# Four output staging sets and an earlier per-slot tail in the expert loop, and gate statistics of the last four groups moved ahead of routing

A Trainium2 kernel in raw Bass, reviewed for correctness before it was run.

## The reference

~~~python
import numpy as np
import jax
import jax.numpy as jnp
def _softmax(x, axis=-1):
    return jax.nn.softmax(x, axis=axis)
def _gelu(x):
    return jax.nn.gelu(x, approximate=True)
def _silu(x):
    return jax.nn.silu(x)
def _sigmoid(x):
    return jax.nn.sigmoid(x)
def _layernorm(x, axis=-1, eps=1e-05):
    m = jnp.mean(x, axis=axis, keepdims=True)
    v = jnp.var(x, axis=axis, keepdims=True)
    return (x - m) / jnp.sqrt(v + eps)
def _scatter_add(tgt, idx, src, axis=0):
    return tgt.at[idx].add(src)
def _segment_sum(src, seg, n):
    return jax.ops.segment_sum(src, seg, n)
kernel_name = 'mk_adj_ffn_d1_adj_r2_c386f8'
def setup_inputs(seed: int=0):
    np.random.seed(seed)
    _w = jnp.asarray
    def _rec_inputs():
        import jax
        import jax.numpy as jnp
        _gk = jax.random.key(seed)
        x = -0.0002928 + 1 * jax.random.normal(jax.random.fold_in(_gk, 1), (64, 128, 128), jnp.float32)
        _a = jax.random.bernoulli(jax.random.fold_in(_gk, 2), 0.015625, (64, 128, 128))
        _a = jnp.logical_or(_a, jnp.swapaxes(_a, -1, -2))
        _a = jnp.logical_or(_a, jnp.eye(128, dtype=bool))
        adj = _a.astype(jnp.int32)
        return (x, adj)
    x, adj = _rec_inputs()
    def _L0_gnn_setup():
        import jax, jax.numpy as jnp
        import numpy as np
        OUT = 128
        NUM_LAYERS = 3
        def _gru_cell(inp, h, w_ih, w_hh, b_ih, b_hh):
            gi = inp @ w_ih.T + b_ih
            gh = h @ w_hh.T + b_hh
            i_r, i_z, i_n = jnp.split(gi, 3, axis=-1)
            h_r, h_z, h_n = jnp.split(gh, 3, axis=-1)
            r = jax.nn.sigmoid(i_r + h_r)
            z = jax.nn.sigmoid(i_z + h_z)
            n = jnp.tanh(i_n + r * h_n)
            return (1.0 - z) * n + z * h
        key = jax.random.key(seed)
        ks = jax.random.split(key, 8)
        B, N, D = (32, 256, 128)
        x = jax.random.normal(ks[0], (B, N, D), dtype=jnp.float32)
        adj = jax.random.randint(ks[1], (B, N, N), 0, 2, dtype=jnp.int32)
        s = 1.0 / np.sqrt(OUT)
        weight = jax.random.uniform(ks[2], (NUM_LAYERS, OUT, OUT), jnp.float32, -s, s)
        w_ih = jax.random.uniform(ks[3], (3 * OUT, OUT), jnp.float32, -s, s)
        w_hh = jax.random.uniform(ks[4], (3 * OUT, OUT), jnp.float32, -s, s)
        b_ih = jax.random.uniform(ks[5], (3 * OUT,), jnp.float32, -s, s)
        b_hh = jax.random.uniform(ks[6], (3 * OUT,), jnp.float32, -s, s)
        return {'x': x, 'adj': adj, 'weight': weight, 'w_ih': w_ih, 'w_hh': w_hh, 'b_ih': b_ih, 'b_hh': b_hh}
    _L0_gnn_all = _L0_gnn_setup()
    _L0_gnn_in = {k: v for k, v in _L0_gnn_all.items() if k in ('weight', 'w_ih', 'w_hh', 'b_ih', 'b_hh')}
    del _L0_gnn_all
    def _L0_ffn_setup():
        import jax, jax.numpy as jnp
        import numpy as np
        C = 128
        HID = 512
        E = 8
        TEMP = 1.0
        key = jax.random.key(seed)
        ks = jax.random.split(key, 7)
        x = jax.random.normal(ks[0], (8, 8192, C), dtype=jnp.float32)
        W1 = jax.random.normal(ks[1], (C, HID), dtype=jnp.float32) * 0.02
        b1 = jnp.zeros((HID,), dtype=jnp.float32)
        Wg = jax.random.normal(ks[2], (HID, E), dtype=jnp.float32) * 0.02
        bg = jnp.zeros((E,), dtype=jnp.float32)
        Wd = jax.random.normal(ks[3], (E, HID, C), dtype=jnp.float32) * 0.02
        bd = jnp.zeros((E, C), dtype=jnp.float32)
        return {'x': x, 'W1': W1, 'b1': b1, 'Wg': Wg, 'bg': bg, 'Wd': Wd, 'bd': bd}
    _L0_ffn_all = _L0_ffn_setup()
    _L0_ffn_in = {k: v for k, v in _L0_ffn_all.items() if k in ('W1', 'b1', 'Wg', 'bg', 'Wd', 'bd')}
    del _L0_ffn_all
    return {'x': x, 'adj': adj, 'L0_gnn_weight': _L0_gnn_in['weight'], 'L0_gnn_w_ih': _L0_gnn_in['w_ih'], 'L0_gnn_w_hh': _L0_gnn_in['w_hh'], 'L0_gnn_b_ih': _L0_gnn_in['b_ih'], 'L0_gnn_b_hh': _L0_gnn_in['b_hh'], 'L0_ffn_W1': _L0_ffn_in['W1'], 'L0_ffn_b1': _L0_ffn_in['b1'], 'L0_ffn_Wg': _L0_ffn_in['Wg'], 'L0_ffn_bg': _L0_ffn_in['bg'], 'L0_ffn_Wd': _L0_ffn_in['Wd'], 'L0_ffn_bd': _L0_ffn_in['bd']}
def reference(x, adj, L0_gnn_weight, L0_gnn_w_ih, L0_gnn_w_hh, L0_gnn_b_ih, L0_gnn_b_hh, L0_ffn_W1, L0_ffn_b1, L0_ffn_Wg, L0_ffn_bg, L0_ffn_Wd, L0_ffn_bd):
    import jax
    import jax.numpy as jnp
    def _L0_gnn_ref(x, adj, weight, w_ih, w_hh, b_ih, b_hh):
        import jax, jax.numpy as jnp
        import numpy as np
        OUT = 128
        NUM_LAYERS = 3
        def _gru_cell(inp, h, w_ih, w_hh, b_ih, b_hh):
            gi = inp @ w_ih.T + b_ih
            gh = h @ w_hh.T + b_hh
            i_r, i_z, i_n = jnp.split(gi, 3, axis=-1)
            h_r, h_z, h_n = jnp.split(gh, 3, axis=-1)
            r = jax.nn.sigmoid(i_r + h_r)
            z = jax.nn.sigmoid(i_z + h_z)
            n = jnp.tanh(i_n + r * h_n)
            return (1.0 - z) * n + z * h
        A = (adj != 0).astype(x.dtype)
        h = x
        L = weight.shape[0]
        for i in range(L):
            m = jnp.einsum('bnd,de->bne', h, weight[i])
            aggr = jnp.einsum('bst,bsd->btd', A, m)
            h = _gru_cell(aggr, h, w_ih, w_hh, b_ih, b_hh)
        return h
    def _L0_ffn_ref(x, W1, b1, Wg, bg, Wd, bd):
        import jax, jax.numpy as jnp
        import numpy as np
        C = 128
        HID = 512
        E = 8
        TEMP = 1.0
        orig_shape = x.shape
        xf = x.reshape(-1, orig_shape[-1])
        H = jax.nn.gelu(xf @ W1 + b1, approximate=False)
        probs = jax.nn.softmax((H @ Wg + bg) / TEMP, axis=-1)
        assign = jnp.argmax(probs, axis=-1)
        out = jnp.zeros_like(xf)
        for e in range(Wd.shape[0]):
            y = H @ Wd[e] + bd[e]
            sel = (assign == e)[:, None]
            out = out + jnp.where(sel, probs[:, e:e + 1] * y, 0.0)
        return out.reshape(orig_shape)
    x = x + _L0_gnn_ref(_layernorm(x, axis=-1), adj, L0_gnn_weight, L0_gnn_w_ih, L0_gnn_w_hh, L0_gnn_b_ih, L0_gnn_b_hh)
    x = x + _L0_ffn_ref(_layernorm(x, axis=-1), L0_ffn_W1, L0_ffn_b1, L0_ffn_Wg, L0_ffn_bg, L0_ffn_Wd, L0_ffn_bd)
    return x
_drawn_inputs = setup_inputs
def setup_inputs(seed=0):
    import zlib
    import numpy as np
    out = dict(_drawn_inputs(seed))
    spreads = {'L0_ffn_b1': (0.0, 0.8), 'L0_ffn_bg': (0.0, 0.5), 'L0_ffn_bd': (0.0, 0.681)}
    factors = {'L0_ffn_W1': 5.896, 'L0_ffn_Wg': 5.659, 'L0_ffn_Wd': 7.728}
    for name, (base, spread) in spreads.items():
        noise = np.random.default_rng([zlib.crc32(name.encode()), seed]).standard_normal(out[name].shape)
        drawn = base * np.exp(spread * noise) if base else spread * noise
        out[name] = jnp.asarray(drawn.astype(out[name].dtype))
    for name, factor in factors.items():
        out[name] = (out[name] * factor).astype(out[name].dtype)
    return out
~~~

## The kernel before

This version passed the check below.

Parts that the change does not touch are left out, as marked.

~~~python
import concourse.bass as bass
from concourse import mybir
from contextlib import ExitStack
fp32 = mybir.dt.float32
f32r = mybir.dt.float32r
bf16 = mybir.dt.bfloat16
i32 = mybir.dt.int32
u32 = mybir.dt.uint32
ALU = mybir.AluOpType
ACT = mybir.ActivationFunctionType
AX = mybir.AxisListType
P = 128
GR = 4
NT = GR * P
LAYERS = 3
QUAD = 4
UNITS = QUAD * LAYERS
def build(nc, x, adj, W, w_ih, w_hh, b_ih, b_hh, W1, b1, Wg, bg, Wd, bd, out):
    GRAPHS = x.shape[0]
    GROUPS = GRAPHS // GR
    QUADS = GROUPS // QUAD
    TOK = GRAPHS * P
    HID = W1.shape[1]
    KC = HID // P
    CT = P // KC
    E = Wd.shape[0]
    EPS = 1e-5
    REGION = TOK + P
    ROW = P + 4
    MEAN, RSTD, PROB, TOKEN = P, P + 1, P + 2, P + 3
    SLOTS = (TOK + E * (P - 1)) // P
    SGROUPS = -(-SLOTS // GR)
    FINE = SGROUPS - 3
    RING = 6
    NOBODY = 1 << 20
    EARLY = 8
    ACT_ROWS = 3
    EARLY_SG = (EARLY * GR - E + 1) // GR
    EARLY_SLOTS = EARLY_SG * GR
    LATE_SLOTS = SLOTS - EARLY_SLOTS
    h_out = out.rearrange("a n c -> (a n) c")
    sorted_rows = nc.dram_tensor("sorted_rows", ((E + 1) * REGION, ROW), fp32).ap()
    ctx = ExitStack()
    with ctx:
        def sb(name, shape, dt=fp32):
            return ctx.enter_context(nc.sbuf_tensor(name, shape, dt))
        def sem(name):
            return ctx.enter_context(nc.semaphore(name))
        ident = sb("ident", [P, P])
        half = sb("half", [P, QUAD * GR])
        before = sb("before", [P, P], bf16)
        ones = sb("ones", [P, P], bf16)
# ... lines 53 to 69 left out
        A = sb("A", [P, QUAD, NT], f32r)
# ... lines 71 to 108 left out
        row_tab, wd_tab, bd_tab = (tables[:, k, :] for k in range(3))
        pad_tab = sb("pad_tab", [1, E], i32)
        padrow = sb("padrow", [P, ROW])
        adj_f = adj_i[:, :, :].rearrange("p g n -> p (g n)").bitcast(fp32)
        HT = adj_f[:, 0:2 * KC * NT].rearrange("p (b k n) -> p b k n", b=2, k=KC)
        rows = adj_f[:, 2 * KC * NT:2 * KC * NT + RING * GR * ROW].rearrange(
            "p (b s r) -> p b s r", b=RING, s=GR)
        home = sb("home", [P, SGROUPS, GR], u32)
        yb = r_sb[:, :, :].rearrange("p b (s c) -> p b s c", s=GR)
        yo = cand[:, :, :].rearrange("p b (s c) -> p b s c", s=GR)
        bank = [ctx.enter_context(nc.psum_tensor(f"bank{i}", [P, NT], fp32)) for i in range(8)]
        pR, pZ, pGH, pGI, pAG, pT, pF, pX = bank
        WF = (pGI, pF, pX)
        LG = (pX, pAG)
        TAB = pF[0:1, P:4 * P]
        hh_in, ih_in, wl_in = sem("hh_in"), sem("ih_in"), sem("wl_in")
        ffn_in = sem("ffn_in")
        padded = sem("padded")
        b_in = sem("b_in")
        x_in, adj_in = [sem("x_in"), sem("x_in_odd")], [sem("adj_in"), sem("adj_in_odd")]
        passed = sem("passed")
        blank_ok = sem("blank_ok")
        c_id, c_msk, c_gp, c_dv = sem("c_id"), sem("c_msk"), sem("c_gp"), sem("c_dv")
        hh_tr, ih_tr, wl_tr, wt_sb, wf_ps = (sem(n) for n in ("hh_tr", "ih_tr", "wl_tr", "wt_sb", "wf_ps"))
        whi_done, wlo_done = sem("whi_done"), sem("wlo_done")
        w1_hi_done, w1_lo_done = sem("w1_hi_done"), sem("w1_lo_done")
        hh_ps, r_ps, z_ps, in_ps, ag_ps, t_ps, f_ps = (
# ... lines 136 to 140 left out
        bn_ok, mv_ok, var_ok, rstd_ok, xn_ok, shift_ok = (
            sem(n) for n in ("bn_ok", "mv_ok", "var_ok", "rstd_ok", "xn_ok", "shift_ok"))
        diff_ok, zd_ok, htlo_ok, x0lo_ok, x0lo_first = (
            sem(n) for n in ("diff_ok", "zd_ok", "htlo_ok", "x0lo_ok", "x0lo_first"))
        g_bn, g_mv, g_rstd, g_xn, g_t, g_xhi, g_xlo, g_w1, g_h, g_lg, g_lgT = (
            sem("g_" + n) for n in ("bn", "mv", "rstd", "xn", "t", "xhi", "xlo", "w1", "h", "lg", "lgT"))
        g_dve, g_sh, g_oh, g_th, g_rk, g_prob, g_pos, g_out, g_pdve, g_place, g_base = (
            sem("g_" + n) for n in ("dve", "sh", "oh", "th", "rk", "prob", "pos", "out", "pdve", "place", "base"))
        g_xn_act, g_shift = sem("g_xn_act"), sem("g_shift")
        g_tok, g_nw, g_lg4 = sem("g_tok"), sem("g_nw"), sem("g_lg4")
        g_early, g_late = g_out, sem("g_out_late")
        tb, t_ch, tab_ps, tab_ok, pad_ok = sem("tb"), sem("t_ch"), sem("tab_ps"), sem("tab_ok"), sem("pad_ok")
        t_made, t_ends, t_zero, t_used, t_late = (sem("t_" + n) for n in ("made", "ends", "zero", "used", "late"))
        e_in, e_xn, e_t, e_xhi, e_xlo, e_w1, e_h, e_y, e_yb, e_yo, e_out = (
            sem("e_" + n) for n in ("in", "xn", "t", "xhi", "xlo", "w1", "h", "y", "yb", "yo", "out"))
        e_home = sem("e_home")
        e_out = [e_out, sem("e_out_odd")]
        e_in = [e_in] + [sem(f"e_in{n}") for n in range(1, RING)]
        def hold(eng, s, value):
            if not isinstance(value, int) or value > 0:
                eng.wait_ge(s, value)
        def places(engine, row, sg, top):
            _, found = nc.values_load_multi_w_load_instructions(row[0:1, sg * GR:sg * GR + slots(sg)], engines=(engine,),
                                                                min_val=0, max_val=top)
            return found
        def settle(eng):
            eng.sem_inc(passed, 1)
        UN = UNITS * QUADS
        KINDS = {"all": (0, 1, 2), "first": (0,), "later": (1, 2), "inner": (0, 1), "last": (2,)}
        def layer(u):
            return (u % UNITS) // QUAD
        def exists(u):
            return 0 <= u < UN
        def first(u):
            return exists(u) and layer(u) == 0
        def made(kind, u):
            return sum(1 for v in range(u + 1) if layer(v) in KINDS[kind])
        def group(u):
            return (u // UNITS) * QUAD + u % QUAD
        def graph0(u):
            return group(u) * GR
        def ahead(s):
            return (3, 3, 2, 1, 3) if s < 3 else (9, 8, 5, 2, 2)
        STATS, SCALE, NORMAL, SPLIT, EDGES = range(5)
        EARLY_STATS = GROUPS - QUAD
        GATE_STATS = 3 + UNITS
        def before_gate(g):
            return GATE_STATS + (g // QUAD) * UNITS + (g % QUAD) * 2
        FIRST_STEPS = 3
        STATS_FROM = 3
        RETIRE = (6, 12)
        DVE_LOW = (0, 2)
        ACT_UNITS = 2
        FFN_WEIGHTS = UN - 9
        GATE_ROWS = UN - 7
        def landed(n, ways):
            return (n // ways + 1) * (GR * 16)
        def inside(s, n):
            return 0 <= s < n
        FFN_LOADS = 16 * 6
        def slots(sg):
            return min(GR, SLOTS - sg * GR)
        def cols(sg):
            return slots(sg) * P
        def sent(half):
            return sum(slots(sg) for sg in range(SGROUPS) if sg % 2 == half)
        block = ctx.enter_context(nc.Block())
        @block.sync
        def _(sp):
            xv = x.rearrange("g n c -> n g c")
            av = adj.rearrange("g s t -> s g t")
            def load_x(g):
                sp.dma_start(xres[:, g * GR:(g + 1) * GR, :], xv[:, g * GR:(g + 1) * GR, :]).then_inc(x_in[g % 2], 16)
            def load_adj(g):
                sp.dma_start(adj_i[:, g * GR:(g + 1) * GR, :], av[:, g * GR:(g + 1) * GR, :]).then_inc(adj_in[g % 2], 16)
            load_x(0)
            sp.dma_start(wraw[:, 3:6, :], w_hh.rearrange("(g p) e -> p g e", p=P)).then_inc(hh_in, 16)
            load_adj(0)
            for g in range(1, GROUPS):
                if g >= 2:
                    sp.wait_ge(x_in[g % 2], g // 2 * 16)
                    sp.wait_ge(adj_in[g % 2], g // 2 * 16)
                load_x(g)
                load_adj(g)
            sp.dma_start(w1raw[:], W1[:, :]).then_inc(ffn_in, 16)
            sp.dma_start(wd_sb[:].rearrange("p (e k c) -> p e k c", e=E, k=KC),
                         Wd.rearrange("e (k p) c -> p e k c", p=P)).then_inc(ffn_in, 16)
            sp.wait_ge(padded, 1)
            sp.dma_start(wg_sb[:, :, 0:E], Wg.rearrange("(k p) e -> p k e", p=P)).then_inc(ffn_in, 16)
            sp.dma_start(b1c[:], b1.rearrange("(k p) -> p k", p=P), allow_slow_non_contiguous=True).then_inc(ffn_in, 16)
            sp.dma_start(bd_bc[:], bd.rearrange("e c -> (e c)").partition_broadcast(P)).then_inc(ffn_in, 16)
            sp.dma_start(bg_bc[:], bg.partition_broadcast(P)).then_inc(ffn_in, 16)
            sp.wait_ge(c_gp, 8)
            sp.dma_start(sorted_rows[E * REGION:E * REGION + P, :], padrow[:]).then_inc(pad_ok, 16)
            def load_rows(sg):
                start = places(mybir.EngineType.SP, row_tab, sg, E * REGION)
                if sg >= RING:
                    sp.wait_ge(e_yo, (sg - RING + 1) * GR)
                for j in range(slots(sg)):
                    sp.dma_start(rows[:, sg % RING, j, :], sorted_rows[bass.ds(start[j], P), :]).then_inc(
                        e_in[sg % RING], 16)
            sp.wait_ge(tab_ok, 1)
            sp.wait_ge(g_early, EARLY * GR * 16)
            for sg in range(RING):
                load_rows(sg)
            sp.wait_ge(t_ends, 1)
            for e in range(E):
                end = sp.value_load(pad_tab[0:1, e:e + 1], min_val=e * REGION, max_val=e * REGION + TOK)
                sp.dma_start(sorted_rows[bass.ds(end, P), :], padrow[:]).then_inc(pad_ok, 16)
            for sg in range(RING, EARLY_SG):
                load_rows(sg)
            sp.wait_ge(tab_ok, 2)
            sp.wait_ge(g_late, (GROUPS - EARLY) * GR * 16)
            sp.wait_ge(pad_ok, (E + 1) * 16)
            for sg in range(EARLY_SG, SGROUPS):
                load_rows(sg)
            sp.wait_ge(e_out[0], sent(0) * 16)
            sp.wait_ge(e_out[1], sent(1) * 16)
        @block.gpsimd
        def _(pool):
            nc.gpsimd.memset(ident[:], 0.0).then_inc(c_id, 1)
            nc.gpsimd.memset(ones[:], 1.0).then_inc(c_msk, 1)
            nc.gpsimd.memset(wg_sb[:], 0.0).then_inc(padded, 1)
            nc.gpsimd.memset(oh[:, :, GR, :], 0.0).then_inc(c_msk, 1)
            pool.wait_ge(c_id, 1)
            nc.gpsimd.affine_select(out=ident[:], in_=ident[:], compare_op=ALU.not_equal, fill=1.0, base=0,
                                    pattern=[[-1, P]], channel_multiplier=1).then_inc(c_id, 1)
            pool.wait_ge(c_msk, 2)
            nc.gpsimd.affine_select(out=before[:], in_=ones[:], compare_op=ALU.is_gt, fill=0.0, base=0,
                                    pattern=[[1, P]], channel_multiplier=-1).then_inc(c_msk, 1)
            nc.gpsimd.memset(half[:], -0.5).then_inc(c_gp, 1)
            nc.gpsimd.iota(ids[:], [[P, GRAPHS]], base=0, channel_multiplier=1).then_inc(c_gp, 1)
            nc.gpsimd.iota(iot[:], [[0, GR], [-1, E]], base=E, channel_multiplier=0).then_inc(c_gp, 1)
# ... lines 274 to 284 left out
            def old_state(u):
                g, b = u % QUAD, u % 2
                hold(pool, n_ok, made("all", u))
                nc.gpsimd.tensor_tensor(diff[:, b, :], hT[:, g, :], n_sb[:, b, :], ALU.subtract).then_inc(diff_ok, 1)
                hold(pool, diff_ok, made("all", u))
                nc.gpsimd.tensor_tensor(diff[:, b, :], z_sb[:, g, :], diff[:, b, :], ALU.mult).then_inc(zd_ok, 1)
# ... lines 291 to 318 left out
            def row_scale(u):
                var = mv[:, u % QUAD, :, 1]
                hold(pool, mv_ok, made("first", u))
                nc.gpsimd.tensor_scalar(var, var, EPS, None, ALU.add).then_inc(var_ok, 1)
                if u >= ACT_UNITS:
                    nc.gpsimd.tensor_scalar(shift_by[:, u % QUAD, :], mv[:, u % QUAD, :, 0], -1.0, None,
                                            ALU.mult).then_inc(shift_ok, 1)
                hold(pool, var_ok, made("first", u))
                nc.gpsimd.tensor_tensor(var, var, half[:, 0:GR], ALU.pow).then_inc(rstd_ok, 1)
                if u >= ACT_UNITS:
                    pool.wait_ge(shift_ok, 2 * (made("first", u) - ACT_UNITS) - 1)
# ... lines 330 to 332 left out
            def row_scales(batch):
                var = xrow[:, batch * QUAD * GR:(batch + 1) * QUAD * GR, RSTD]
                pool.wait_ge(g_mv, (batch + 1) * QUAD)
                nc.gpsimd.tensor_scalar(var, var, EPS, None, ALU.add).then_inc(g_nw, 1)
                pool.wait_ge(g_nw, batch + 1)
                nc.gpsimd.tensor_tensor(var, var, half[:], ALU.pow).then_inc(g_rstd, 1)
                which = slice(batch * QUAD * GR, (batch + 1) * QUAD * GR)
                nc.gpsimd.tensor_scalar(gshift[:, which], xrow[:, which, MEAN], -1.0, None, ALU.mult).then_inc(g_shift, 1)
                pool.wait_ge(g_rstd, batch + 1)
                pool.wait_ge(g_shift, 2 * batch + 1)
                nc.gpsimd.tensor_tensor(gshift[:, which], gshift[:, which], var, ALU.mult).then_inc(g_shift, 1)
            def gate_step(s):
                g = s - 3
                if s == STATS_FROM + QUAD:
                    row_scales(QUADS - 1)
                if inside(g, GROUPS):
                    if g == 0:
                        pool.wait_ge(g_tok, 1)
                    pool.wait_ge(g_prob, g + 1)
                    pool.wait_ge(g_pos, g + 1)
                    settle(pool)
                    for j in range(GR):
                        nc.gpsimd.indirect_dma_start(
                            out=sorted_rows, out_offset=bass.IndirectOffsetOnAxis(ap=pos[:, g, j:j + 1], axis=0),
                            in_=xrow[:, g * GR + j, :], in_offset=None).then_inc(g_early if g < EARLY else g_late, 16)
            def step(s):
                if inside(s - 1, SGROUPS):
                    b = (s - 1) % 2
                    pool.wait_ge(e_home, s)
                    for j in range(slots(s - 1)):
                        pool.wait_ge(e_yo, (s - 1) * GR + j + 1)
                        settle(pool)
                        nc.gpsimd.indirect_dma_start(
                            out=h_out, out_offset=bass.IndirectOffsetOnAxis(
                                ap=home[:, s - 1, j:j + 1], axis=0),
                            in_=yo[:, b, j, :], in_offset=None, bounds_check=TOK - 1, oob_is_err=False).then_inc(e_out[b], 16)
            row_scale(0)
            row_scale(1)
            for s in range(FIRST_STEPS):
                first_step(s)
            for s in range(FIRST_STEPS, UN + 1):
                step_gnn(s)
            for s in range(3, GROUPS + 3):
                gate_step(s)
            for s in range(1, SGROUPS + 1):
                step(s)
                if s in RETIRE:
                    nc.gpsimd.drain()
        @block.tensor
        def _(pe):
# ... lines 383 to 404 left out
            def neighbours(u):
                if layer(u) == 0:
# ... lines 407 to 410 left out
                    else:
                        pe.wait_ge(x0lo_ok, made("first", u) - sum(v < u for v in DVE_LOW))
                else:
                    hold(pe, hnhi_ok, made("later", u))
# ... lines 415 to 497 left out
            HB = (pR, pZ, pGH, pGI)
# ... lines 499 to 503 left out
            def gate_step(s):
# ... lines 505 to 544 left out
                if inside(s - 2, GROUPS):
                    b = (s - 2) % 2
                    if s == 2:
                        pe.wait_ge(c_msk, 3)
                        pe.wait_ge(x1_ok, GROUPS)
                    pe.wait_ge(g_oh, s - 1)
                    hold(pe, g_pos, s - 2)
# ... lines 552 to 573 left out
            def turned_rows(sg):
                pe.wait_ge(e_xn, sg * GR + slots(sg))
                for j in range(slots(sg)):
                    last = nc.tensor.transpose(pT[:, j * P:(j + 1) * P], xn[:, sg % 2, j * P:(j + 1) * P], ident[:])
                last.then_inc(e_t, 1)
            held = []
            def weights_at(sg):
                if sg == 0:
                    pe.wait_ge(tab_ok, 1)
                if sg == EARLY_SG:
                    pe.wait_ge(tab_ok, 2)
                return places(mybir.EngineType.PE, wd_tab, sg, (E - 1) * KC * P)
            def expert(sg, j, o, at):
                for k in range(KC):
                    last = nc.tensor.matmul(o, HT[:, sg % 2, k, j * P:(j + 1) * P], wd_sb[:, bass.ds(at + k * P, P)],
                                            start=(k == 0), stop=(k == KC - 1))
                return last
            def slot_alone(sg, j, at):
                n = sg * GR + j
                k = n - FINE * GR
                hold(pe, e_yb, n - 2 if k >= 3 else (0, (FINE - 1) * GR, FINE * GR)[k])
                expert(sg, j, YB[(n - FINE * GR) % 3][:, 0:P], at[j]).then_inc(e_y, 1)
            YB = (pF, pAG, pX)
            def step(s):
                if inside(s, SGROUPS):
                    rows_ready(s)
                    hidden(s % 2, (0, 1), e_w1)
                    at = weights_at(s - 1)
                    hidden(s % 2, (2, 3), e_w1)
                    if s == SGROUPS - 2:
                        held.append(weights_at(s))
                if inside(s + 1, SGROUPS):
                    turned_rows(s + 1)
                if inside(s - 1, SGROUPS):
                    o = (pX, pAG)[(s - 1) % 2]
                    if s - 1 < 2:
                        pe.wait_ge(g_lgT, GROUPS - 1 + (s - 1))
# ... lines 611 to 619 left out
            def last_rows():
# ... lines 621 to 630 left out
                slot_alone(one, 3, at_one)
                pe.wait_ge(e_h, SGROUPS * KC)
                for j in range(slots(two)):
                    slot_alone(two, j, at_two)
# ... lines 635 to 650 left out
        def _(act):
# ... lines 652 to 673 left out
            def new_state(u):
                hold(act, cand_ok, made("all", u))
                nc.scalar.activation(n_sb[:, u % 2, :], cand[:, u % 2, :], ACT.Tanh, bias=bi[:, 2:3]).then_inc(n_ok, 1)
            def normalise(u):
                act.wait_ge(shift_ok, 2 * (made("first", u) - ACT_UNITS))
# ... lines 679 to 702 left out
            def step_gnn(s):
                b, u = s % 2, s + 1
                if exists(s):
                    hold(act, ag_ps, made("all", s))
                    nc.scalar.activation(ag_hi[:, b, :], pAG[:], ACT.Copy).then_inc(aghi_ok, 1)
                if exists(s - 1):
                    new_state(s - 1)
# ... lines 710 to 759 left out
            HB = (pR, pZ, pGH, pGI)
# ... lines 761 to 802 left out
        def _(dve):
# ... lines 804 to 814 left out
                dve.wait_ge(bn_ok, made("first", u))
                for j in range(GR):
                    last = nc.vector.bn_aggr(mv[:, u % QUAD, j, :], stats[:, u % QUAD, j, :])
                last.then_inc(mv_ok, 1)
            def normalise(u, j):
                return stt(xn[:, u % QUAD, j * P:(j + 1) * P], xres[:, graph0(u) + j, :], mv[:, u % QUAD, j, 0:1],
                           mv[:, u % QUAD, j, 1:2].to_broadcast([P, P]), ALU.subtract, ALU.mult)
            def gate_stats(g, j):
                return nc.vector.bn_stats(gstats[:, g % 2, j, :], xres[:, g * GR + j, :])
            def gate_moments(g):
                dve.wait_ge(g_bn, g + 1)
                for j in range(GR):
                    last = nc.vector.bn_aggr(xrow[:, g * GR + j, MEAN:PROB], gstats[:, g % 2, j, :])
                last.then_inc(g_mv, 1)
            def gate_normal(g, j):
                at = g * GR + j
                return stt(xn[:, g % 4, j * P:(j + 1) * P], xres[:, at, :], xrow[:, at, MEAN:RSTD],
                           xrow[:, at, RSTD:PROB].to_broadcast([P, P]), ALU.subtract, ALU.mult)
            def turned_low(g):
                dve.wait_ge(g_xhi, g + 1)
                tt(hT_lo[:, g % 2, :], pT[:], hT_hi[:, g % 2, :].bitcast(fp32), ALU.subtract).then_inc(g_xlo, 1)
            def adjacency(u):
                dve.wait_ge(adj_in[group(u) % 2], (group(u) // 2 + 1) * 16)
                ts(A[:, u % QUAD, :].rearrange("p (g n) -> p g n", g=GR),
                   adj_i[:, graph0(u):graph0(u) + GR, :], 0, None, ALU.not_equal).then_inc(adj_ok, 1)
            def first_rows_low(u):
                dve.wait_ge(h0hi_ok, made("first", u))
# ... lines 842 to 887 left out
            def neighbours_low(u):
                hold(dve, aghi_ok, made("all", u))
                tt(ag_lo[:, u % 2, :], pAG[:], ag_hi[:, u % 2, :].bitcast(fp32), ALU.subtract).then_inc(aglo_ok, 1)
            def reset(u):
                hold(dve, r_ok, made("all", u))
                stt(cand[:, u % 2, :], pGH[:], bh[:, 2:3], r_sb[:, u % 2, :], ALU.add, ALU.mult).then_inc(rhn_ok, 1)
            def candidate(u):
                hold(dve, in_ps, made("all", u))
                hold(dve, rhn_ok, made("all", u))
                tt(cand[:, u % 2, :], pGI[:], cand[:, u % 2, :], ALU.add).then_inc(cand_ok, 1)
            def state(u):
                hold(dve, zd_ok, made("all", u))
                tt(hT[:, u % QUAD, :], n_sb[:, u % 2, :], diff[:, u % 2, :], ALU.add).then_inc(h_ok, 1)
            def normal_rows(u):
                dve.wait_ge(rstd_ok, made("first", u))
# ... lines 903 to 905 left out
            def step_gnn(s):
                look = ahead(s)
                measured, edges = s + look[STATS], s + look[EDGES]
                def residual(u):
                    hold(dve, f_ps, made("last", u))
                    gx = xres[:, graph0(u):graph0(u) + GR, :]
                    tt(gx, pF[:].rearrange("p (g n) -> p g n", g=GR), gx, ALU.add).then_inc(x1_ok, 1)
                def rows_low(u):
                    if layer(u) == 0:
# ... lines 915 to 941 left out
                for g in range(EARLY_STATS):
                    if s == before_gate(g):
                        dve.wait_ge(x1_ok, g + 1)
                        gate_stats(g, 0)
                        gate_stats(g, 1)
                    if s == before_gate(g) + 1:
                        gate_stats(g, 2)
                        gate_stats(g, 3).then_inc(g_bn, 1)
            def between(s):
                for g in range(EARLY_STATS):
# ... lines 952 to 954 left out
                if w == 0:
                    nc.vector.tensor_copy(rev[:].rearrange("p g e -> p (g e)"), iot[:]).then_inc(tb, 1)
                    ts(tri[:], tri_i[:], 0.0, None, ALU.is_ge).then_inc(t_ch, 1)
                if w == 1:
                    dve.wait_ge(w1_hi_done, 1)
                    tt(w1_lo[:], w1raw[:], w1_hi[:].bitcast(fp32), ALU.subtract).then_inc(w1_lo_done, 1)
                if w == 2:
                    nc.vector.tensor_copy(slot[:], slot_i[:]).then_inc(t_ch, 1)
                    ts(ecap[:], ecap_i[:], float(REGION), None, ALU.mult).then_inc(tb, 1)
                    ts(base[:], ecap_i[:], float(REGION), None, ALU.mult).then_inc(tb, 1)
                if w == 5:
                    nc.vector.tensor_copy(xrow[:, :, TOKEN], ids[:]).then_inc(g_tok, 1)
            ROUTE, PLACE, SOFT = 3, 3, 4
            def gate_step(s):
                if s == 2:
                    dve.wait_ge(x1_ok, GROUPS)
                    dve.wait_ge(tb, 3)
                    dve.wait_ge(ffn_in, FFN_LOADS)
                route, place = inside(s - 2, GROUPS), inside(s - 3, GROUPS)
                turn, norm = inside(s + 1, GROUPS), inside(s + 3, GROUPS)
                measured = GROUPS - QUAD + s - STATS_FROM
                stat = inside(s - STATS_FROM, QUAD)
                b, d = (s - 2) % 2, (s - 3) % 2
                n, m, k = (s - 2) * ROUTE, (s - 3) * PLACE, (s - 2) * SOFT
                lg = lg4[:, b, :, :]
                if route:
                    dve.wait_ge(g_lg, s - 1)
                    nc.vector.transpose(lgT[:, b, :, :].rearrange("p g c -> p (g c)"), LG[b][:, 0:P]).then_inc(g_lgT, 1)
                if route and not place:
                    dve.wait_ge(g_lgT, s - 1)
                    tt(lg, lgT[:, b, :, 0:E], bg_bc[:].unsqueeze(1).to_broadcast([P, GR, E]), ALU.add).then_inc(g_lg4, 1)
                    dve.wait_ge(g_lg4, s - 1)
                    red(mx[:, b, :], lg, AX.X, ALU.max).then_inc(g_dve, 1)
                if s == EARLY + 5:
                    tabled(0, EARLY_SLOTS, 1)
                if place:
                    dve.wait_ge(g_rk, s - 2)
                    tt(rk[:, d, :, :], pF[:, 0:GR * E].rearrange("p (g e) -> p g e", g=GR),
                       base[:].unsqueeze(1).to_broadcast([P, GR, E]), ALU.add).then_inc(g_place, 1)
                if route and place:
# ... lines 995 to 1005 left out
                if place:
                    dve.wait_ge(g_place, m + 1)
                    tt(base[:], pF[:, GR * E:(GR + 1) * E], base[:], ALU.add).then_inc(g_base, 1)
                    tt(rk[:, d, :, :], rk[:, d, :, :], oh[:, d, 0:GR, :], ALU.mult).then_inc(g_place, 1)
                if stat:
                    gate_stats(measured, 1)
                if route:
                    dve.wait_ge(g_sh, s - 1)
                    stt(mt[:, b, :, :], sh[:, b, :, :], 0.0, rev[:], ALU.is_ge, ALU.mult).then_inc(g_dve, 1)
                if place:
                    dve.wait_ge(g_place, m + 2)
# ... lines 1017 to 1025 left out
                if stat:
                    gate_stats(measured, 3).then_inc(g_bn, 1)
                if route:
                    dve.wait_ge(g_dve, n + 3)
# ... lines 1030 to 1052 left out
                if route:
                    dve.wait_ge(g_pdve, k + 2)
                    stt(ex[:, b, :, :], th[:, b, :, :], 1.0, num[:, b, :, :], ALU.add, ALU.mult).then_inc(g_pdve, 1)
                if route:
                    dve.wait_ge(g_pdve, k + 3)
                    red(ssum[:, b, :], ex[:, b, :, :], AX.X, ALU.add).then_inc(g_pdve, 1)
                if route:
                    dve.wait_ge(g_pdve, k + 4)
                    nc.vector.reciprocal(xrow[:, (s - 2) * GR:(s - 1) * GR, PROB], ssum[:, b, :]).then_inc(g_prob, 1)
                if place:
                    dve.wait_ge(g_base, s - 2)
            def tabled(first, count, nth):
                dve.wait_ge(tab_ps, nth)
                nc.vector.tensor_copy(tables[:, :, first:first + count],
                                      TAB.rearrange("o (k p) -> o k p", k=3)[:, :, 0:count]).then_inc(tab_ok, 1)
            def full_blocks_counted():
                tt(nf[:], base[:], ecap[:], ALU.subtract).then_inc(t_ch, 1)
                dve.wait_ge(t_ch, 3)
                nc.vector.tensor_copy(ni[:], nf[:]).then_inc(t_ch, 1)
                dve.wait_ge(t_ch, 4)
                ts(ni[:], ni[:], 7, None, ALU.arith_shift_right).then_inc(t_ch, 1)
                dve.wait_ge(t_ch, 5)
                nc.vector.tensor_copy(nblk[:], ni[:]).then_inc(t_ch, 1)
# ... lines 1076 to 1080 left out
                dve.wait_ge(t_ch, 9)
                ts(le[:], cum[:], slot[:, 0:1], None, ALU.is_le).then_inc(t_ch, 1)
                tt(room[:], nblk[:], cum[:], ALU.subtract).then_inc(t_ch, 1)
            def full_blocks_placed():
# ... lines 1085 to 1091 left out
                dve.wait_ge(t_ch, 14)
                stt(rsum[:], slot[:], float(P), rsum[:], ALU.mult, ALU.add).then_inc(t_ch, 1)
                dve.wait_ge(t_ch, 15)
                ts(tab[:, 0:1], rsum[:], float(E * REGION), None, ALU.min).then_inc(t_made, 1)
                ts(room[:], room[:], float(EARLY_SLOTS), 0.0, ALU.add, ALU.max).then_inc(t_used, 1)
                dve.wait_ge(t_used, 1)
# ... lines 1098 to 1100 left out
                tt(shift[:], used[:, 1:E + 1], used[:, 0:E], ALU.subtract).then_inc(t_used, 1)
                ts(first_used[:], used[:, 0:1], float(P), None, ALU.mult).then_inc(t_used, 1)
                dve.wait_ge(t_used, 3)
                ts(shift[:], shift[:], float(P), None, ALU.mult).then_inc(t_used, 1)
            def rest():
                nc.vector.tensor_copy(pad_tab[:], base[0:1, :]).then_inc(t_ends, 1)
                tt(nf[:], base[:], ecap[:], ALU.subtract).then_inc(t_late, 1)
                dve.wait_ge(t_late, 1)
                ts(ni[:], nf[:], float(P - 1), None, ALU.add).then_inc(t_late, 1)
                dve.wait_ge(t_late, 2)
                ts(ni[:], ni[:], 7, None, ALU.arith_shift_right).then_inc(t_late, 1)
                dve.wait_ge(t_late, 3)
                nc.vector.tensor_copy(nf[:], ni[:]).then_inc(t_late, 1)
# ... lines 1114 to 1122 left out
                dve.wait_ge(t_late, 9)
                ts(le[:], cum[:], slot[:, 0:1], None, ALU.is_le).then_inc(t_late, 1)
                dve.wait_ge(t_late, 10)
                red(esum[:], le[:], AX.X, ALU.add).then_inc(t_late, 1)
# ... lines 1127 to 1131 left out
                dve.wait_ge(t_late, 13)
                stt(rsum[:], slot[:], float(P), rsum[:], ALU.mult, ALU.add).then_inc(t_late, 1)
                dve.wait_ge(t_late, 14)
                ts(tab[:, 0:1], rsum[:], first_used[:, 0:1], float(E * REGION), ALU.add, ALU.min).then_inc(t_made, 1)
# ... lines 1136 to 1139 left out
            def rows_normal(sg):
                b, r = sg % 2, sg % RING
                dve.wait_ge(e_in[r], landed(sg, RING) - (GR - slots(sg)) * 16)
                hold(dve, e_t, sg - 1)
                for j in range(slots(sg)):
                    ts(xn[:, b, j * P:(j + 1) * P], rows[:, r, j, 0:P], rows[:, r, j, MEAN:MEAN + 1],
                       rows[:, r, j, RSTD:RSTD + 1], ALU.subtract, ALU.mult).then_inc(e_xn, 1)
            def step(s):
                fine = s - 1 >= FINE
                if inside(s + 1, SGROUPS) and not fine:
                    split_rows(s + 1)
                if inside(s + 2, SGROUPS):
                    rows_normal(s + 2)
                if inside(s - 1, SGROUPS):
                    b, r = (s - 1) % 2, (s - 1) % RING
                    o = (pX, pAG)[b]
                    if s >= 3:
                        dve.wait_ge(e_out[b], landed(s - 3, 2))
                    if s - 1 == 0:
                        dve.wait_ge(tab_ok, 1)
                    if s - 1 == EARLY_SG:
                        dve.wait_ge(tab_ok, 2)
                    at = places(mybir.EngineType.DVE, bd_tab, s - 1, (E - 1) * P)
                    nc.vector.tensor_copy(home[:, s - 1, 0:slots(s - 1)], rows[:, r, 0:slots(s - 1), TOKEN]).then_inc(e_home, 1)
                    def product(j, y):
                        tt(yb[:, b, j, :], y, bd_bc[:, bass.ds(at[j], P)], ALU.add).then_inc(e_yb, 1)
                    def result(j):
                        dve.wait_ge(e_yb, (s - 1) * GR + j + 1)
                        stt(yo[:, b, j, :], yb[:, b, j, :], rows[:, r, j, PROB:PROB + 1], rows[:, r, j, 0:P],
                            ALU.mult, ALU.add).then_inc(e_yo, 1)
                    if fine:
                        for j in range(slots(s - 1)):
                            n = (s - 1) * GR + j
                            dve.wait_ge(e_y, n + 1)
                            product(j, YB[(n - FINE * GR) % 3][:, 0:P])
                            result(j)
                            if j == 0 and inside(s + 1, SGROUPS):
                                split_rows(s + 1)
                    else:
                        dve.wait_ge(e_y, s * GR)
                        product(0, o[:, 0:P])
                        for j in range(1, GR):
                            product(j, o[:, j * P:(j + 1) * P])
                            result(j - 1)
                        result(GR - 1)
            YB = (pF, pAG, pX)
            opening()
            for s in range(FIRST_STEPS):
                first_step(s)
            for s in range(FIRST_STEPS, UN):
                step_gnn(s)
            for s in range(3):
                step_gnn(UN + s)
                gate_step(s)
            for s in range(3, EARLY + 3):
# ... lines 1195 to 1210 left out
_INS = ['x', 'adj', 'L0_gnn_weight', 'L0_gnn_w_ih', 'L0_gnn_w_hh', 'L0_gnn_b_ih', 'L0_gnn_b_hh',
        'L0_ffn_W1', 'L0_ffn_b1', 'L0_ffn_Wg', 'L0_ffn_bg', 'L0_ffn_Wd', 'L0_ffn_bd']
def kernel(**inputs):
# ... lines 1214 to 1219 left out
    for name in _INS:
        a = _np.ascontiguousarray(inputs[name])
        arrays[f"in_{name}_dram"] = a
        args.append(nc.dram_tensor(f"in_{name}_dram", a.shape, _mybir.dt.from_np(a.dtype), kind="ExternalInput").ap())
    shape = inputs['x'].shape
    args.append(nc.dram_tensor("out_0_dram", shape, _mybir.dt.float32, kind="ExternalOutput").ap())
# ... lines 1226 to 1229 left out
~~~

## The change

The change loosens the tail of the expert phase and the entry to the gate phase. Expert results now rotate through four staging buffers, made from `cand` and `n_sb`, each with its own completion semaphore, so the vector engine waits on the scatter from four slot groups back instead of two. The per-slot treatment of the final groups starts one group earlier, with the PSUM rotation reordered to suit. Layer-norm statistics for the last four groups are taken in gate steps 0 to 2, so Pool can finish the final row scales before it starts scattering gated rows.

~~~diff
--- before.py
+++ after.py
@@ -29,10 +29,11 @@
     ROW = P + 4
     MEAN, RSTD, PROB, TOKEN = P, P + 1, P + 2, P + 3
     SLOTS = (TOK + E * (P - 1)) // P
     SGROUPS = -(-SLOTS // GR)
-    FINE = SGROUPS - 3
+    FINE = SGROUPS - 4
     RING = 6
+    SETS = 4
     NOBODY = 1 << 20
     EARLY = 8
     ACT_ROWS = 3
     EARLY_SG = (EARLY * GR - E + 1) // GR
@@ -114,9 +115,9 @@
         rows = adj_f[:, 2 * KC * NT:2 * KC * NT + RING * GR * ROW].rearrange(
             "p (b s r) -> p b s r", b=RING, s=GR)
         home = sb("home", [P, SGROUPS, GR], u32)
         yb = r_sb[:, :, :].rearrange("p b (s c) -> p b s c", s=GR)
-        yo = cand[:, :, :].rearrange("p b (s c) -> p b s c", s=GR)
+        yo = [half_of[:, b, :].rearrange("p (s c) -> p s c", s=GR) for half_of in (cand, n_sb) for b in range(2)]
         bank = [ctx.enter_context(nc.psum_tensor(f"bank{i}", [P, NT], fp32)) for i in range(8)]
         pR, pZ, pGH, pGI, pAG, pT, pF, pX = bank
         WF = (pGI, pF, pX)
         LG = (pX, pAG)
@@ -153,9 +154,9 @@
         t_made, t_ends, t_zero, t_used, t_late = (sem("t_" + n) for n in ("made", "ends", "zero", "used", "late"))
         e_in, e_xn, e_t, e_xhi, e_xlo, e_w1, e_h, e_y, e_yb, e_yo, e_out = (
             sem("e_" + n) for n in ("in", "xn", "t", "xhi", "xlo", "w1", "h", "y", "yb", "yo", "out"))
         e_home = sem("e_home")
-        e_out = [e_out, sem("e_out_odd")]
+        e_out = [e_out] + [sem(f"e_out{n}") for n in range(1, SETS)]
         e_in = [e_in] + [sem(f"e_in{n}") for n in range(1, RING)]
         def hold(eng, s, value):
             if not isinstance(value, int) or value > 0:
                 eng.wait_ge(s, value)
@@ -186,9 +187,8 @@
         GATE_STATS = 3 + UNITS
         def before_gate(g):
             return GATE_STATS + (g // QUAD) * UNITS + (g % QUAD) * 2
         FIRST_STEPS = 3
-        STATS_FROM = 3
         RETIRE = (6, 12)
         DVE_LOW = (0, 2)
         ACT_UNITS = 2
         FFN_WEIGHTS = UN - 9
@@ -201,10 +201,10 @@
         def slots(sg):
             return min(GR, SLOTS - sg * GR)
         def cols(sg):
             return slots(sg) * P
-        def sent(half):
-            return sum(slots(sg) for sg in range(SGROUPS) if sg % 2 == half)
+        def sent(n):
+            return sum(slots(sg) for sg in range(SGROUPS) if sg % SETS == n)
         block = ctx.enter_context(nc.Block())
         @block.sync
         def _(sp):
             xv = x.rearrange("g n c -> n g c")
@@ -253,10 +253,10 @@
             sp.wait_ge(g_late, (GROUPS - EARLY) * GR * 16)
             sp.wait_ge(pad_ok, (E + 1) * 16)
             for sg in range(EARLY_SG, SGROUPS):
                 load_rows(sg)
-            sp.wait_ge(e_out[0], sent(0) * 16)
-            sp.wait_ge(e_out[1], sent(1) * 16)
+            for n in range(SETS):
+                sp.wait_ge(e_out[n], sent(n) * 16)
         @block.gpsimd
         def _(pool):
             nc.gpsimd.memset(ident[:], 0.0).then_inc(c_id, 1)
             nc.gpsimd.memset(ones[:], 1.0).then_inc(c_msk, 1)
@@ -342,9 +342,9 @@
                 pool.wait_ge(g_shift, 2 * batch + 1)
                 nc.gpsimd.tensor_tensor(gshift[:, which], gshift[:, which], var, ALU.mult).then_inc(g_shift, 1)
             def gate_step(s):
                 g = s - 3
-                if s == STATS_FROM + QUAD:
+                if s == 3:
                     row_scales(QUADS - 1)
                 if inside(g, GROUPS):
                     if g == 0:
                         pool.wait_ge(g_tok, 1)
@@ -356,17 +356,17 @@
                             out=sorted_rows, out_offset=bass.IndirectOffsetOnAxis(ap=pos[:, g, j:j + 1], axis=0),
                             in_=xrow[:, g * GR + j, :], in_offset=None).then_inc(g_early if g < EARLY else g_late, 16)
             def step(s):
                 if inside(s - 1, SGROUPS):
-                    b = (s - 1) % 2
+                    b = (s - 1) % SETS
                     pool.wait_ge(e_home, s)
                     for j in range(slots(s - 1)):
                         pool.wait_ge(e_yo, (s - 1) * GR + j + 1)
                         settle(pool)
                         nc.gpsimd.indirect_dma_start(
                             out=h_out, out_offset=bass.IndirectOffsetOnAxis(
                                 ap=home[:, s - 1, j:j + 1], axis=0),
-                            in_=yo[:, b, j, :], in_offset=None, bounds_check=TOK - 1, oob_is_err=False).then_inc(e_out[b], 16)
+                            in_=yo[b][:, j, :], in_offset=None, bounds_check=TOK - 1, oob_is_err=False).then_inc(e_out[b], 16)
             row_scale(0)
             row_scale(1)
             for s in range(FIRST_STEPS):
                 first_step(s)
@@ -592,9 +592,9 @@
                 n = sg * GR + j
                 k = n - FINE * GR
                 hold(pe, e_yb, n - 2 if k >= 3 else (0, (FINE - 1) * GR, FINE * GR)[k])
                 expert(sg, j, YB[(n - FINE * GR) % 3][:, 0:P], at[j]).then_inc(e_y, 1)
-            YB = (pF, pAG, pX)
+            YB = (pF, pX, pAG)
             def step(s):
                 if inside(s, SGROUPS):
                     rows_ready(s)
                     hidden(s % 2, (0, 1), e_w1)
@@ -820,8 +820,14 @@
                 return stt(xn[:, u % QUAD, j * P:(j + 1) * P], xres[:, graph0(u) + j, :], mv[:, u % QUAD, j, 0:1],
                            mv[:, u % QUAD, j, 1:2].to_broadcast([P, P]), ALU.subtract, ALU.mult)
             def gate_stats(g, j):
                 return nc.vector.bn_stats(gstats[:, g % 2, j, :], xres[:, g * GR + j, :])
+            def gate_measured(g):
+                dve.wait_ge(x1_ok, g + 1)
+                for j in range(GR):
+                    last = gate_stats(g, j)
+                last.then_inc(g_bn, 1)
+                gate_moments(g)
             def gate_moments(g):
                 dve.wait_ge(g_bn, g + 1)
                 for j in range(GR):
                     last = nc.vector.bn_aggr(xrow[:, g * GR + j, MEAN:PROB], gstats[:, g % 2, j, :])
@@ -971,13 +977,15 @@
                     dve.wait_ge(tb, 3)
                     dve.wait_ge(ffn_in, FFN_LOADS)
                 route, place = inside(s - 2, GROUPS), inside(s - 3, GROUPS)
                 turn, norm = inside(s + 1, GROUPS), inside(s + 3, GROUPS)
-                measured = GROUPS - QUAD + s - STATS_FROM
-                stat = inside(s - STATS_FROM, QUAD)
+                measured = GROUPS - 1
+                stat = s == 2
                 b, d = (s - 2) % 2, (s - 3) % 2
                 n, m, k = (s - 2) * ROUTE, (s - 3) * PLACE, (s - 2) * SOFT
                 lg = lg4[:, b, :, :]
+                if s == 0:
+                    gate_measured(GROUPS - 4)
                 if route:
                     dve.wait_ge(g_lg, s - 1)
                     nc.vector.transpose(lgT[:, b, :, :].rearrange("p g c -> p (g c)"), LG[b][:, 0:P]).then_inc(g_lgT, 1)
                 if route and not place:
@@ -1058,8 +1066,10 @@
                     red(ssum[:, b, :], ex[:, b, :, :], AX.X, ALU.add).then_inc(g_pdve, 1)
                 if route:
                     dve.wait_ge(g_pdve, k + 4)
                     nc.vector.reciprocal(xrow[:, (s - 2) * GR:(s - 1) * GR, PROB], ssum[:, b, :]).then_inc(g_prob, 1)
+                if s < 2:
+                    gate_measured(GROUPS - 3 + s)
                 if place:
                     dve.wait_ge(g_base, s - 2)
             def tabled(first, count, nth):
                 dve.wait_ge(tab_ps, nth)
@@ -1150,23 +1160,23 @@
                     split_rows(s + 1)
                 if inside(s + 2, SGROUPS):
                     rows_normal(s + 2)
                 if inside(s - 1, SGROUPS):
-                    b, r = (s - 1) % 2, (s - 1) % RING
+                    b, r, y = (s - 1) % 2, (s - 1) % RING, (s - 1) % SETS
                     o = (pX, pAG)[b]
-                    if s >= 3:
-                        dve.wait_ge(e_out[b], landed(s - 3, 2))
+                    if s > SETS:
+                        dve.wait_ge(e_out[y], landed(s - 1 - SETS, SETS))
                     if s - 1 == 0:
                         dve.wait_ge(tab_ok, 1)
                     if s - 1 == EARLY_SG:
                         dve.wait_ge(tab_ok, 2)
                     at = places(mybir.EngineType.DVE, bd_tab, s - 1, (E - 1) * P)
                     nc.vector.tensor_copy(home[:, s - 1, 0:slots(s - 1)], rows[:, r, 0:slots(s - 1), TOKEN]).then_inc(e_home, 1)
-                    def product(j, y):
-                        tt(yb[:, b, j, :], y, bd_bc[:, bass.ds(at[j], P)], ALU.add).then_inc(e_yb, 1)
+                    def product(j, sums):
+                        tt(yb[:, b, j, :], sums, bd_bc[:, bass.ds(at[j], P)], ALU.add).then_inc(e_yb, 1)
                     def result(j):
                         dve.wait_ge(e_yb, (s - 1) * GR + j + 1)
-                        stt(yo[:, b, j, :], yb[:, b, j, :], rows[:, r, j, PROB:PROB + 1], rows[:, r, j, 0:P],
+                        stt(yo[y][:, j, :], yb[:, b, j, :], rows[:, r, j, PROB:PROB + 1], rows[:, r, j, 0:P],
                             ALU.mult, ALU.add).then_inc(e_yo, 1)
                     if fine:
                         for j in range(slots(s - 1)):
                             n = (s - 1) * GR + j
@@ -1181,9 +1191,9 @@
                         for j in range(1, GR):
                             product(j, o[:, j * P:(j + 1) * P])
                             result(j - 1)
                         result(GR - 1)
-            YB = (pF, pAG, pX)
+            YB = (pF, pX, pAG)
             opening()
             for s in range(FIRST_STEPS):
                 first_step(s)
             for s in range(FIRST_STEPS, UN):
~~~

## The check

The check is the build for the chip, then a run in the instruction-level simulator with its race detector on. The run must end, and the outputs must be finite and agree with the reference within bounds. The ways it can end:

A. it passes
B. a data race: two accesses to the same memory (SBUF, PSUM or DRAM) that nothing orders, a PSUM bank conflict among them
C. a semaphore race: a wait that different increments can meet, or an increment or clear that is not ordered with a wait and can change what the wait sees
D. deadlock or hang: instructions wait on each other for ever, whether the build finds the cycle, the simulator stops, or the run times out
E. NaN or inf turns up in an output or on the way
F. wrong values: finite, but they differ from the reference by more than the check allows
G. a read of memory that was never written or still holds another tile's data, or an access out of bounds
H. the build refuses the kernel: no space, an operand or instruction that the hardware rules do not allow, or a check of the builder such as low-precision accumulation
I. the chip stops the program with an error

## The review, before the run

Constants: TOK = 8192, SLOTS = 71, SGROUPS = 18 (the last group has 3 slots), GROUPS = 16, UN = 48, EARLY_SG = 6. FINE goes from 15 to 14.

**PSUM rotation.** This is the easiest thing to break.
- Coarse groups use `(pX, pAG)[sg % 2]`, so group 12 uses pX and group 13 uses pAG.
- `slot_alone` waits for `(0, (FINE - 1) * GR, FINE * GR)[k]` = 0, 52, 56.
- With `YB = (pF, pX, pAG)`, k=1 takes pX after 52 products (through group 12), and k=2 takes pAG after 56 (through group 13). The old order would have been wrong here; PE and DVE were both swapped.
- From k=3, `n - 2` covers the product three slots back, which is the same bank.
- pF was last read for the second table. PE passed `tab_ok` 2 at group 6.

**Fine path at s=15.** DVE now runs `split_rows(16)` after slot 56's product and result.
- Of the splits, PE step 15 needs only the one that `rows_ready(15)` waits for, from DVE step 14. It issues `turned_rows(16)` before slot 56, so ScalarE can supply the high part.
- Slot 59 waits for `e_yb` 57, which precedes the split. There is no cycle.
- `rows_normal(17)` now precedes that split, but holds on `e_t` ≥ 16 itself, which covers its xn half.

**Staging buffers.** `yo[y]` is written by DVE and read by the Pool scatter.
- Reuse at sg ≥ 4 waits on `e_out[y]` ≥ `landed(sg - 4, 4)`. For sg=4 that is 64, exactly the four DMAs of group 0. No later group has touched that semaphore yet, so no other increments can meet the wait.
- Final waits: `sent` = 20, 19, 16, 16, which sums to 71.
- `n_sb` was written by ScalarE's Tanh and read by Pool in `old_state` and by DVE in `state`. DVE's `zd_ok` wait follows Pool's read, so the first reuse at groups 2 and 3 is ordered after that read.
- `n_sb` is used without a bitcast, unlike the f32r tiles, and its halves are NT wide, so the view fits.

**Ordering lost with the two-back wait.** `yb` still alternates between two halves.
- product(sg) overwrites what result(sg-2) read.
- Both run on DVE, and the `e_yb` waits in group sg-1 complete behind result(sg-2).
- `home` has its own column per group. The `rows` ring is guarded by `e_yo`.

**Gate statistics.** `EARLY_STATS` covers groups 0–11.
- Group 12 is measured at the start of gate step 0, 13 at its end, 14 at the end of step 1, and 15 in step 2 through `stat`.
- The old wait for `x1_ok` = 16 in gate step 2, after `step_gnn(50)`, means residuals trail by at most three steps. The residuals for units 44, 45, 46 and 47 are therefore already in DVE's stream at each of these points.
- `g_bn` still counts in group order up to 16. `gstats` parity alternates, with each `gate_moments` between reuses.
- Pool's `row_scales(QUADS - 1)` at s=3 waits for `g_mv` 16, all from DVE by gate step 2. Nothing in that step needs Pool's scatters. The scales are needed first at step 9, for group 12.

**Least trusted place.** `stat` now fires at s=2, where `place` is false; before, it fired only at steps 3–6 with both flags true.
- The shown pieces (`gate_stats(measured, 1)` and `3`) stand under a bare `if stat:`.
- Pieces 0 and 2 and the call of `gate_moments(measured)` are in omitted lines. If piece 0 sat under `if route and place:`, one graph would get stale statistics. If the moments call sat under `place`, Pool would hang.
- The size of the omitted spans fits flat conditionals.
- Also unseen is PE's test for the fine path in `step`; it must be `>= FINE`, as DVE's is, since groups 14 and 15 both go through it now.

**Resources and numerics.** There is no new SBUF and there are two more semaphores. The arithmetic is unchanged.

Chances: A 84%, B 4%, C 1%, D 4%, E 1%, F 3%, G 1%, H 2%, I 0%.

Forecast: A

## The result

The version passed the check. It also gave the right result on a Trainium2 chip.

## An earlier try

An earlier version of this change failed with a data race:

~~~text
PsumBankConflict: PSUM bank conflict (core 0): PE WRITE(bank4) and the earlier DVE READ(bank4) both use PSUM bank 4, partitions 0-31, and nothing orders them: the earlier instruction is DVE instruction #1114 and engine PE is only synchronized with DVE instructions through #1107. Two engines may not access one 2048-byte PSUM bank within the same 32-partition quadrant at the same time, reads included and whether or not their bytes overlap (here partitions 0-127 on DVE and 0-127 on PE): the bank is one single-ported RAM per partition and the hardware does not arbitrate. On trn2 the NEFF runs to completion and NRT reports TRAINIUM_NC_ERROR_TYPE_PSUM_COLLISION (NRT_EXEC_COMPLETED_WITH_ERR, code 1004), a colliding read can return corrupted data and a colliding Activation or DVE write is mostly dropped; measured for every pairing of a PE write, an Activation read or write and a DVE read or write in one block, clean across quadrants and across banks. Order the two with a semaphore wait, or put them on different banks. (neuron-cc's scheduler fences such pairs, in a pass concourse does not run; Tile serializes the accesses to each PSUM bank.)
[cut]
~~~

From that version to this one:

~~~diff
--- before.py
+++ after.py
@@ -587,19 +587,19 @@
                 for k in range(KC):
                     last = nc.tensor.matmul(o, HT[:, sg % 2, k, j * P:(j + 1) * P], wd_sb[:, bass.ds(at + k * P, P)],
                                             start=(k == 0), stop=(k == KC - 1))
                 return last
             def slot_alone(sg, j, at):
                 n = sg * GR + j
                 k = n - FINE * GR
                 hold(pe, e_yb, n - 2 if k >= 3 else (0, (FINE - 1) * GR, FINE * GR)[k])
                 expert(sg, j, YB[(n - FINE * GR) % 3][:, 0:P], at[j]).then_inc(e_y, 1)
-            YB = (pF, pAG, pX)
+            YB = (pF, pX, pAG)
             def step(s):
                 if inside(s, SGROUPS):
                     rows_ready(s)
                     hidden(s % 2, (0, 1), e_w1)
                     at = weights_at(s - 1)
                     hidden(s % 2, (2, 3), e_w1)
                     if s == SGROUPS - 2:
                         held.append(weights_at(s))
                 if inside(s + 1, SGROUPS):
@@ -1186,19 +1186,19 @@
                             if j == 0 and inside(s + 1, SGROUPS):
                                 split_rows(s + 1)
                     else:
                         dve.wait_ge(e_y, s * GR)
                         product(0, o[:, 0:P])
                         for j in range(1, GR):
                             product(j, o[:, j * P:(j + 1) * P])
                             result(j - 1)
                         result(GR - 1)
-            YB = (pF, pAG, pX)
+            YB = (pF, pX, pAG)
             opening()
             for s in range(FIRST_STEPS):
                 first_step(s)
             for s in range(FIRST_STEPS, UN):
                 step_gnn(s)
             for s in range(3):
                 step_gnn(UN + s)
                 gate_step(s)
             for s in range(3, EARLY + 3):
~~~

## Why

**PSUM rotation in the expert tail.** An earlier try decides this point. The `bank` list makes pAG bank 4, pF bank 6 and pX bank 7. Coarse groups use `(pX, pAG)[sg % 2]`. With `FINE = 14`, the last two coarse groups are 12 in pX and 13 in pAG.

`slot_alone` guards its first three uses with `(0, (FINE - 1) * GR, FINE * GR)[k]`, which is 0, 52 and 56. A value of 52 covers DVE's products through group 12 only, and 56 covers group 13. The order `(pF, pX, pAG)` therefore pairs pX with 52 and pAG with 56.

The earlier try kept `(pF, pAG, pX)`. Slot 57 could then write pAG after 52 products, while DVE might still be reading group 13's sums there. The tool reported that pair: "PE WRITE(bank4) and the earlier DVE READ(bank4)". In the kernel before, `FINE` was 15, so groups 13 (pAG) and 14 (pX) came last and the old order matched. Moving `FINE` by one swapped the parity. The diff between the two tries reorders `YB` on both engines and nothing else.

From k = 3 on, `n - 2` covers the product three slots back, which used the same bank.

**Four staging sets.** DVE writes `yo[y]` and Pool's scatter reads it. For group sg ≥ 4, `dve.wait_ge(e_out[y], landed(s - 1 - SETS, SETS))` asks for (sg // 4) × 64. That is every scatter of the earlier groups in the set: 64 for group 4 and 256 for group 17. Group sg's own scatters wait on `e_yo`, which DVE raises after this wait, so no later increment can meet it. The final waits use 20, 19, 16 and 16 scatters, 71 in all.

A slip here would have been to keep `if s >= 3` and `landed(s - 3, 2)` with the new sets (not run). At s = 3, DVE would wait for 64 on `e_out[2]`, and group 2's results come later in DVE's code. Pool's scatter of group 2 stands behind those results through `e_yo`. Neither engine would go on.

**Borrowed `n_sb`.** Its last uses in the graph layers are Pool's subtract in `old_state` and DVE's add in `state`. `state` waits for `zd_ok`, which Pool raises after waiting for `diff_ok`. Both reads are done before group 2 writes there: DVE's own is covered by its `e_yb` waits in groups 0 and 1.

**`yb`.** It still has two halves, and DVE no longer waits on group sg-2's scatters first. The write and the old read are both on DVE, with the `e_yb` waits of group sg-1 between them.

**Later split.** At DVE step 15, `split_rows(16)` follows slot 56. Slots 57 to 59 need `e_yb` values of 52, 56 and 57, all raised by then. PE places `turned_rows(16)` before these slots, so no cycle forms.

**Gate statistics.** Groups 12 and 13 are measured in gate step 0, group 14 in step 1 and group 15 in step 2, so `g_bn` still rises in group order. Pool's wait in `row_scales(QUADS - 1)` is for `g_mv` ≥ 16, and DVE reaches that value by gate step 2. Pool's code for the scatters comes after this wait, and the shown code of DVE's first three gate steps waits for no scatter.

**Not settled.** Parts of the `stat` pieces in `gate_step`, PE's test for the fine path and `split_rows` are among the left-out lines. The pass shows that they work together, not how. No timing is shown.

## On a chip

This version also gave the right result on a Trainium2 chip, so the question is closed for that run, though not for every timing between engines. By the Trainium skill's PSUM page the hardware does not arbitrate a shared bank, and colliding reads near the edge of the overlap can be wrong without an error. The ordering therefore rests on the waits in the code more than on one clean run.

## The review in hindsight

The forecast was right. The deciding step was the first one: "k=1 takes pX after 52 products (through group 12), and k=2 takes pAG after 56 (through group 13). The old order would have been wrong here". The earlier try confirms it: with the old order the run failed on bank 4, which is pAG. The review found this from the parity of `(pX, pAG)[sg % 2]` and the guard values, and it checked that PE and DVE were both changed.

The staging counts (64 for the first reuse, 20 + 19 + 16 + 16 = 71) and the check of `yb` after the shorter wait was removed also hold.

It placed least trust in the `stat` branch, because some of its pieces are in left-out lines. That was a fair reserve, and the pass shows that the pieces do run when `place` is false.

## What to carry to other kernels

When a constant that splits a loop into two schedules moves by one, recompute which bank each of the last trips before the split uses, and match every guard value to its bank. A table of banks and a table of wait values that are indexed together must be checked against each other, and the table of banks must be the same on the producer and on the consumer. When a buffer gets more sets, recount the first reuse, the last partial trip and the final waits. Then look for other buffers that relied on the wait that was loosened.
